# A change to a kernel

A Trainium2 kernel in raw Bass. Each change is traced through the code before it is run; then its result is given, and at the end why.

## The inputs

From the reference program:

~~~python
kernel_name = 'mk_early_fusion_d2_tok_img768_r4_841083'
~~~

The reference program's inputs, by name, type and shape:

~~~text
x: float32 [64, 3, 64, 64]
txt: float32 [64, 32, 192]
L0_tok_conv_w: float32 [192, 3, 16, 16]
L0_tok_conv_b: float32 [192]
L0_tok_pos_table: float32 [1024, 192]
L0_attn_ln1_w: float32 [192]
L0_attn_ln1_b: float32 [192]
L0_attn_ln2_w: float32 [192]
L0_attn_ln2_b: float32 [192]
L0_attn_decay: float32 [192]
L0_attn_first: float32 [192]
L0_attn_Wk_a: float32 [192, 192]
L0_attn_Wv_a: float32 [192, 192]
L0_attn_Wr_a: float32 [192, 192]
L0_attn_Wo_a: float32 [192, 192]
L0_attn_Wk_f: float32 [768, 192]
L0_attn_Wv_f: float32 [192, 768]
L0_attn_Wr_f: float32 [192, 192]
L0_ffn_w_fc: float32 [768, 192]
L0_ffn_b_fc: float32 [768]
L0_ffn_w_proj: float32 [192, 768]
L0_ffn_b_proj: float32 [192]
L0_ffn_alpha_e: float32 [3]
L0_ffn_alpha_r: float32 [3]
L1_attn_w_in: float32 [576, 192]
L1_attn_w_out: float32 [192, 192]
L1_ffn_router_w: float32 [8, 192]
L1_ffn_w1: float32 [8, 512, 192]
L1_ffn_w2: float32 [8, 192, 512]
~~~

## The kernel

This version passes the check below. Parts that the changes do not touch are left out, as marked.

~~~python
from contextlib import ExitStack
import numpy as np
import concourse.bass as bass
from concourse import mybir
F32 = mybir.dt.float32
BF16 = mybir.dt.bfloat16
U32 = mybir.dt.uint32
I32 = mybir.dt.int32
ALU = mybir.AluOpType
ACT = mybir.ActivationFunctionType
AX = mybir.AxisListType
RMAX = bass.bass_isa.ReduceOp.max
RADD = bass.bass_isa.ReduceOp.add
P = 128
B, T, C = 64, 48, 192
TP, TX = 16, 32
HC = C // 2
NG, GB = 8, 8
GT = GB * T
NT = 3 * NG
# ... lines 21 to 23 left out
ROWS = GB + GB // 2
TS = T + 1
EPS = 1e-5
NEG = -1e38
NH, DH = 12, 16
MAGIC = 12582912.0
EMBEDS, RATIOS = (96, 144, 192), (2, 3, 4)
NE, ID = 8, 512
# ... lines 32 to 37 stand in the diff
NP = B // 2
PP = 112
NS = NP // 2
SETW = 2 * NH * T
class Straight:
    def __init__(self, sem):
        self.sem, self.n = sem, 0
    def on(self, eng):
        self.eng = eng
        return self
    def did(self, ins):
        self.n += 1
        ins.then_inc(self.sem, 1)
    def settle(self):
        self.eng.wait_ge(self.sem, self.n)
class Steps:
    def __init__(self, eng, sem, per=0):
        self.eng, self.sem, self.per, self.base, self.n = eng, sem, per, 0, 0
    def turn(self, i):
        assert self.n in (0, self.per)
        self.base, self.n = i * self.per, 0
    def did(self, ins):
        self.n += 1
        ins.then_inc(self.sem, 1)
    def settle(self):
        self.eng.wait_ge(self.sem, self.base + self.n)
    def end(self):
        assert self.n == self.per, (self.n, self.per)
def bcast(ap, n, at):
    v = ap.unsqueeze(at)
    shape = list(v.shape)
    shape[at] = n
    return v.broadcast_to(shape)
def program(nc, a, out, X_rows, Y_rows):
    ctx = ExitStack()
    with ctx:
        def sb(name, shape, dt=F32, scope=ctx):
            return scope.enter_context(nc.sbuf_tensor(name, shape, dt))
        def sem(name):
            return ctx.enter_context(nc.semaphore(name))
# ... lines 78 to 87 left out
                    def _(gp):
                        for x in self.all:
                            gp.sem_clear(x)
                self.scope.close()
        PS = ctx.enter_context(nc.psum_tensor("PS", [P, 8, 512], F32))
        straight = Straight(sem("straight"))
        passed = sem("passed")
        H = sb("H", [P, NT, C])
        ident = sb("ident", [P, P])
        identb = sb("identb", [P, P], BF16)
        neghalf = sb("neghalf", [P, 16])
        stat = sb("stat", [P, 3, 6])
        mv = sb("mv", [P, 3, 2])
        varp = sb("varp", [P, 3])
        rstd = sb("rstd", [P, 3])
        def norm(v, steps, src, dst, var_ready, rstd_ready, count, ready=None, meanwhile=None):
# ... lines 104 to 114 left out
            for j in range(3):
                ins = v.tensor_scalar(dst[:, j, :], src[:, j, :], mv[:, j, 0:1], rstd[:, j:j + 1],
# ... lines 117 to 121 left out
        def rsqrt(g, var_ready, rstd_ready, count):
            g.wait_ge(var_ready, count)
            g.tensor_tensor(out=rstd[:, :], in0=varp[:, :], in1=neghalf[:, 0:3],
                            op=ALU.pow).then_inc(rstd_ready, 1)
# ... lines 126 to 128 left out
        with att:
            SC = sb("SC", [P, 24], F32, att)
# ... lines 131 to 134 left out
            with stage:
# ... lines 136 to 138 left out
                with real:
                    Q = sb("Qf", [HC, 2, B * T], F32, real)
                    K = sb("Kf", [HC, 2, B * T], F32, real)
# ... lines 142 to 148 left out
                score_maximum(nc, straight, sem, sb, PS, SC, Qp, Kp, Qs, Ks)
                softmax_rows(nc, straight, passed, sem, sb, PS, SC, Qp, Kp, Qs, Ks, E, RS)
                CTX = sb("CTX", [P, NP, C], F32, stage)
                context(nc, straight, passed, sem, sb, PS, SC, identb, E, RS, Vi, CTX)
                Y = E[:, 0:4, :].rearrange("p a n -> p (a n)").rearrange("p (j c) -> p j c", c=C)
                R = E[:, 4:8, :].rearrange("p a n -> p (a n)").rearrange("p (j c) -> p j c", c=C)
                project_out(nc, straight, passed, sem, sb, PS, SC, H, identb, norm, rsqrt, CTX, wout, Y, R)
                batch_norm(nc, straight, sem, sb, PS, SC, H, ident, neghalf, Y, R)
        moe = ExitStack()
# ... lines 158 to 171 stand in the diff
    scope = ExitStack()
    with scope:
        def sb(name, shape, dt=F32):
            return sb_(name, shape, dt, scope)
# ... lines 176 to 207 left out
        with nc.Block() as block:
            @block.sync
            def _(sp):
                def load(dst, src):
                    sp.dma_start(dst, src).then_inc(s["weights"], 16)
# ... lines 213 to 221 left out
            NW = 9
# ... lines 223 to 232 left out
            def _(v):
# ... lines 234 to 317 left out
                def largest(g, behind):
# ... lines 319 to 439 left out
def seen(eng, held):
    eng.sem_inc(held, 1)
# ... lines 442 to 444 left out
        self.v, self.st, self.t = v, steps, table
    def col(self, k):
        return self.t[:, k:k + 1]
    def op(self, dst, src, s1, s2, op0, op1=None):
# ... lines 449 to 460 left out
        def sb(name, shape, dt=F32):
            return sb_(name, shape, dt, scope)
# ... lines 463 to 482 left out
            def _(gp):
                gp.wait_ge(s["maxes"], 1)
                gp.partition_all_reduce(MX[:, 8:13], MX[:, 0:5], P, RMAX).then_inc(s["all"], 1)
            @block.scalar
            def _(act):
                act.wait_ge(s["scales"], 1)
                for n, X, f in ((HC, K, F_K), (PP, V, F_V)):
                    act.activation(X[0:n, :, :], X[0:n, :, :], ACT.Identity, scale=SC[0:n, f:f + 1],
                                   bias=SC[0:n, 17:18]).then_inc(s["steps"], 1)
# ... lines 492 to 527 left out
    for slot in range(2):
# ... lines 529 to 563 left out
    for src, dst in ((Qp, Qs), (Kp, Ks)):
# ... lines 565 to 573 left out
            def _(sp):
                stage_all(sp, Qp, Kp, Qs, Ks, s)
            @block.tensor
            def _(pe):
                all_scores(pe, PS, Qs, Ks, s)
            @block.gpsimd
            def _(gp):
                gp.wait_ge(s["maxes"], 1)
                gp.partition_all_reduce(m[:, 3:4], m[:, 0:1], P, RMAX).then_inc(s["all"], 1)
# ... lines 583 to 587 left out
                loop = Steps(v, s["loop_dve"], 4)
# ... lines 589 to 614 left out
        def sb(name, shape, dt=F32):
            return sb_(name, shape, dt, scope)
# ... lines 617 to 623 left out
            def _(sp):
                stage_all(sp, Qp, Kp, Qs, Ks, s)
            @block.tensor
            def _(pe):
                all_scores(pe, PS, Qs, Ks, s)
# ... lines 629 to 692 left out
        def sb(name, shape, dt=F32):
            return sb_(name, shape, dt, scope)
# ... lines 695 to 715 left out
            def _(gp):
                gp.wait_ge(s["maxes"], 1)
                gp.partition_all_reduce(m[:, 2:3], m[:, 0:1], P, RMAX).then_inc(s["all"], 1)
# ... lines 719 to 761 left out
                def turned(g):
                    for q in range(4):
                        act.wait_ge(s["turned"], g * 4 + q + 1)
                        act.activation(AT[0:PP, q, :], PS[0:PP, q, :].bitcast(BF16)[:, 0:6 * PP], ACT.Identity
                                       ).then_inc(s["at"], 1)
# ... lines 767 to 782 left out
                loop = Steps(v, s["loop_dve"], 1)
# ... lines 784 to 821 left out
        def sb(name, shape, dt=F32):
            return sb_(name, shape, dt, scope)
# ... lines 824 to 828 left out
        hx = sb("hx", [P, 3, C])
        hn = sb("hn7", [P, 3, C])
        m = sb("m7", [P, 4])
        LOOP = 10
        with nc.Block() as block:
            @block.gpsimd
            def _(gp):
                with gp.Fori(0, NG) as g:
                    rsqrt(gp, s["var"], s["rstd"], g + 1)
                gp.wait_ge(s["maxes"], 1)
                gp.partition_all_reduce(m[:, 2:3], m[:, 0:1], P, RMAX).then_inc(s["all"], 1)
# ... lines 840 to 897 left out
                loop = Steps(v, s["loop_dve"], LOOP)
# ... lines 899 to 936 left out
def batch_norm(nc, straight, sem, sb_, PS, SC, H, ident, neghalf, Y, R):
    scope = ExitStack()
    with scope:
        def sb(name, shape, dt=F32):
            return sb_(name, shape, dt, scope)
        s = {n: sem("p8_" + n) for n in ("ones", "r", "mean", "centred", "square", "var", "vard", "column",
                                         "columns_in", "pow", "diag", "spread", "maxes", "all")}
        ones = sb("ones8", [P, P])
        SQ = sb("SQ", [P, NT, C])
        vr = sb("vr", [P, C])
        one = sb("one8", [HC, P])
# ... lines 948 to 950 left out
        with nc.Block() as block:
# ... lines 952 to 961 left out
            def _(act):
                for k in range(NQ):
                    act.wait_ge(s["centred"], k + 1)
                    act.activation(SQ[:, k * QT:(k + 1) * QT, :], R[:, k * QT:(k + 1) * QT, :], ACT.Square
                                   ).then_inc(s["square"], 1)
# ... lines 967 to 985 left out
            def _(v):
# ... lines 987 to 1018 left out
                sc.inverse(16, S_RN)
                st.did(v.tensor_scalar(R[:, :, :], R[:, :, :], SC[:, 16:17], MAGIC, ALU.mult, ALU.add))
                st.settle()
                st.did(v.tensor_scalar(R[:, :, :], R[:, :, :], -MAGIC, SC[:, S_RN:S_RN + 1], ALU.add, ALU.mult))
# ... lines 1023 to 1069 stand in the diff
                def load(dst, src):
                    sp.dma_start(dst, src).then_inc(s["weights"], 16)
                load(rw[:, :, :], a["router"])
# ... lines 1073 to 1281 stand in the diff
    st.did(v.tensor_scalar(imp[:, 0, :], imp[:, 1, :], -1.0, 1.0 - 0.9, ALU.add, ALU.mult))
    st.did(v.tensor_tensor(SEL[:, :, :], ONE[:, 0, :, :], ONE[:, 1, :, :], ALU.add))
    st.settle()
    st.did(v.tensor_scalar(imp[:, 0, :], imp[:, 0, :], 1.0, 0.01, ALU.add, ALU.add))
# ... lines 1286 to 1302 left out
        st.did(v.tensor_reduce(GK[:, k, :], PK[:, k, :, :], AX.X, ALU.add))
    st.settle()
def experts(nc, straight, passed, sem, sb_, PS, ident, W1, W2, PR, ONE, imp, GK, blocks, X_rows, Y_rows):
    scope = ExitStack()
# ... lines 1307 to 1359 stand in the diff
                    pe.wait_ge(s["xT"], b + 1)
                    for c in range(2):
                        mm = pe.matmul(PS[:, 2 + par, :], xT[:, par, c, :],
                                       W1[:, bass.ds(e * 2 + c, 1), :].rearrange("p a n -> p (a n)"),
                                       start=c == 0, stop=c == 1)
                    mm.then_inc(s["up"], 1)
                def turn_hidden(b, par):
                    pe.wait_ge(s["silu"], b + 1)
                    for m in range(4):
                        mm = pe.transpose(PS[:, 4 + par, m * P:(m + 1) * P], h[:, par, m * P:(m + 1) * P],
                                          ident[:, :])
                    mm.then_inc(s["h_turned"], 1)
# ... lines 1372 to 1378 stand in the diff
                                       start=m == 0, stop=m == 3)
# ... lines 1380 to 1397 stand in the diff
                    act.wait_ge(s["turned"], b + 1)
                    if not static(b) or b >= 2:
                        act.wait_ge(s["up"], b - 1)
                    act.activation(xT[:, par, :, :], PS[0:HC, par, 0:2 * P].rearrange("p (c n) -> p c n", c=2),
                                   ACT.Copy).then_inc(s["xT"], 1)
                def silu(b, par, n):
                    act.wait_ge(s["up"], b + 1)
                    if not static(b) or b >= 2:
                        act.wait_ge(s["h_turned"], b - 1)
                    act.activation(h[:, par, :], PS[:, 2 + par, :], ACT.Silu).then_inc(s["silu"], 1)
                def step(b, par, n):
                    silu(b - 1, 1 - par, n)
                    taken(b, par, n)
# ... lines 1411 to 1417 left out
                with act.Fori(2, (NBLK - 1) // 2) as i:
                    for par in range(2):
                        step(i * 2 + par, par, i)
                step(NBLK - 1, 0, NBLK // 2)
# ... lines 1422 to 1449 stand in the diff
        s = {n: sem("p11_" + n) for n in ["rows%d" % q for q in range(NQ)] + ["added", "stored"]}
        yk = sb_("yk", [P, 2, NT, C], F32, scope)
        with nc.Block() as block:
            @block.sync
            def _(sp):
                for q in range(NQ):
                    for k in range(2):
                        r = slice(q * QT, (q + 1) * QT)
                        sp.dma_start(yk[:, k, r, :], Y_rows[k * B * T:(k + 1) * B * T, :].rearrange(
                            "(p t) c -> p t c", p=P)[:, r, :]).then_inc(s["rows%d" % q], 16)
# ... lines 1460 to 1465 left out
            def _(v):
                for q in range(NQ):
                    v.wait_ge(s["rows%d" % q], 32)
                    for k in range(2):
                        for t in range(q * QT, (q + 1) * QT):
                            ins = v.scalar_tensor_tensor(H[:, t, :], yk[:, k, t, :], GK[:, k, t:t + 1], H[:, t, :],
# ... lines 1472 to 1474 left out
def embed_and_mix(nc, straight, passed, a, sem, sb_, PS, H, ident, identb, neghalf, norm, rsqrt):
    scope = ExitStack()
    with scope:
        def sb(name, shape, dt=F32):
            return sb_(name, shape, dt, scope)
# ... lines 1480 to 1495 left out
        x0 = sb("x0", [P, 3, C])
        hck = sb("hck", [P, 3, C])
        x0k = sb("x0k", [P, 3, C])
        hn = sb("hn", [P, 3, C])
        hT = sb("hT", [HC, 2, GT])
# ... lines 1501 to 1504 left out
        A = sb("A", [P, 1 + 2 * ROWS * TS])
# ... lines 1506 to 1519 left out
        x1 = sb("x1", [P, 3, C])
# ... lines 1521 to 1524 left out
        def rows(ps):
            return ps.rearrange("p k (r t) -> p (k r) t", t=64)
# ... lines 1527 to 1537 left out
        NW = 9
        NORM_DVE, FRONT_DVE, BACK_DVE = 15, 14, 7
        with nc.Block() as block:
            @block.sync
            def _(sp):
                def load(dst, src):
                    sp.dma_start(dst, src).then_inc(s["weights"], 16)
# ... lines 1545 to 1611 left out
            def _(pe):
# ... lines 1613 to 1645 left out
                def project(g):
                    pe.wait_ge(s["y"], g * 2 + 2)
                    for j, (Y, r0, nr) in enumerate(((YP, 0, 8), (YX, 0, 4), (YX, 4, 4))):
                        Y = Y[:, :, :]
# ... lines 1650 to 1716 left out
                def load(dst, src):
                    act.dma_start(dst, src).then_inc(s["weights"], 16)
# ... lines 1719 to 1828 left out
                loop = Steps(v, s["loop_dve"], FRONT_DVE)
                back = Steps(v, s["back_dve"], BACK_DVE)
                norms = Steps(v, s["norm_dve"], NORM_DVE)
# ... lines 1832 to 1904 left out
                    v.tensor_tensor(x1[:, :, :], tiles(psT), x0k[:, :, :], ALU.add).then_inc(s["x1"], 1)
# ... lines 1906 to 1993 left out
    rows = [nc.dram_tensor(n, shape, F32, kind="Internal").ap()
            for n, shape in (("x_rows", (NE * ROOM, C + 1)), ("y_rows", (2 * B * T, C)))]
# ... lines 1996 to 2002 left out
~~~

## The check

Each version is built for the chip and then run in the instruction-level simulator with its race detector on. The run must end, and the outputs must be finite and agree with the reference within bounds. A version can fail by a data race, a semaphore race, a deadlock, NaN or inf, wrong values, a read of memory that it has not written, or a refusal by the build. The simulator fills memory that was never written with NaN and refuses most reads of bytes that still belong to an earlier tile.

## Change 1, to the kernel above

~~~diff
--- before.py
+++ after.py
@@ -32,6 +32,8 @@
 NQ = 4
 QT = NT // NQ
 ROOM = B * T + P
+NX = 4
+CHOICES = 2 * NT
 NOWHERE = float(1 << 20)
 NBLK = 2 * B * T // P + NE - 1
 QMAX = 127.0
@@ -158,14 +160,14 @@
         with moe:
             GK = sb("GK", [P, 2, NT], F32, moe)
             blocks = {"expert": sb("block_expert", [P, NBLK], I32, moe),
-                      "row": sb("block_row", [P, NBLK], I32, moe),
-                      "void": sb("block_void", [P, NBLK], F32, moe)}
+                      "from": sb("rows_from", [P, NBLK], U32, moe),
+                      "to": sb("rows_to", [P, NBLK], U32, moe)}
             PR = sb("PR", [P, NT, NE], F32, moe)
             ONE = sb("ONE", [P, 2, NT, NE], F32, moe)
             imp = sb("imp", [P, 2, NE], F32, moe)
             W1 = sb("W1", [HC, NE * 2, ID], F32, moe)
             W2 = sb("W2", [P, NE * 4, C], F32, moe)
-            route(nc, straight, passed, a, sem, sb, PS, H, ident, norm, rsqrt, W1, W2, PR, ONE, imp, blocks, X_rows)
+            route(nc, straight, passed, a, sem, sb, PS, H, ident, neghalf, W1, W2, PR, ONE, imp, blocks, X_rows)
             experts(nc, straight, passed, sem, sb, PS, ident, W1, W2, PR, ONE, imp, GK, blocks, X_rows, Y_rows)
             combine(nc, sem, sb, H, GK, Y_rows, out)
 def ffn_and_project(nc, straight, passed, a, sem, sb_, PS, H, ident, norm, rsqrt, Q, K, V, MX, SC, Qp, Kp):
@@ -1023,47 +1025,51 @@
                 st.settle()
                 st.did(v.tensor_tensor(H[:, :, :], H[:, :, :], R[:, :, :], ALU.add))
                 st.settle()
-def route(nc, straight, passed, a, sem, sb_, PS, H, ident, norm, rsqrt, W1, W2, PR, ONE, imp, blocks, X_rows):
+def route(nc, straight, passed, a, sem, sb_, PS, H, ident, neghalf, W1, W2, PR, ONE, imp, blocks, X_rows):
     scope = ExitStack()
     with scope:
         def sb(name, shape, dt=F32):
             return sb_(name, shape, dt, scope)
-        s = {n: sem("p9_" + n) for n in ("weights", "var", "rstd", "norm", "turned", "xs", "kept", "logits",
-                                         "shifted", "exp", "norm_dve", "loop_dve", "part", "importance",
-                                         "experts", "ids", "chosen", "ranks", "slots", "pads", "sent")}
+        s = {n: sem("p9_" + n) for n in ("weights", "var", "rstd", "applied", "turned", "xs", "logits", "shifted",
+                                         "exp", "part", "importance", "experts", "chosen", "ranks", "lanes",
+                                         "places", "marks", "listed", "rows")}
         rw = sb("rw", [HC, 2, NE])
         iota8 = sb("iota8", [P, NE])
+        rev8 = sb("rev8", [P, NE])
         tri = sb("tri", [P, P])
         ones = sb("ones9", [P, P])
+        trib = sb("trib", [P, P], BF16)
+        onesb = sb("onesb", [P, P], BF16)
         number = sb("number", [P, NBLK])
+        along = sb("along", [P, P])
         lane = sb("lane", [P, 1])
-        home = sb("home", [P, 2, NT])
-        hx = sb("hx9", [P, 3, C])
-        hn = sb("hn9", [P, 3, C])
-        xs = sb("xs9", [HC, 2, GT])
-        lg = sb("lg", [P, 3, NE])
-        ex = sb("ex9", [P, 3, NE])
-        pg = sb("pg", [P, 3, NE])
-        t3 = sb("t3", [P, 3, 3])
-        top = sb("top", [P, 3, 8])
-        idx = sb("idx", [P, 3, 8], U32)
-        idf = sb("idf", [P, 3, 2])
-        one = sb("one9", [P, 2, 3, NE])
-        sel = sb("sel", [P, 3, NE])
-        end = sb("end", [P, 4, NE])
-        off = sb("off", [P, 3, NE])
-        pick = sb("pick", [P, 2, 3, NE])
-        slf = sb("slf", [P, 2, 3])
-        slots = sb("slots", [P, 2, NT], U32)
-        XR = sb("XR", [P, 2, NT, C + 1])
-        pad = sb("pad", [P, C + 1])
-        padf = sb("padf", [P, NE])
-        pads = sb("pads", [P, NE], U32)
+        order = sb("order", [P, CHOICES])
+        carry = sb("carry", [P, NE, NT])
+        stat = sb("stat9", [P, NT, 6])
+        mv = sb("mv9", [P, NT, 2])
+        varp = sb("varp9", [P, NT])
+        rstd = sb("rstd9", [P, NT])
+        shift = sb("shift9", [P, NT])
+        X = sb("X9", [P, NT, C])
+        xs = sb("xs9", [HC, 2, 2, GT])
+        lg = sb("lg", [P, NT, NE])
+        t1 = sb("t9", [P, 6, NT])
+        cand = sb("cand", [P, NT, NE])
+        rest = sb("rest", [P, NT, NE])
+        sel = sb("sel", [P, NT, NE], BF16)
+        upto = sb("upto", [P, NE, NT])
+        off = sb("off", [P, NT, NE])
+        pick = sb("pick", [P, 2, NT, NE])
+        slot = sb("slot", [P, 3, CHOICES])
         nb = sb("nb", [P, 4, NE])
         own = sb("own", [P, NBLK, NE])
-        bt = sb("bt", [P, 4, NBLK])
-        NORM, LOOP = 7, 23
-        NW = 6
+        bt = sb("bt", [P, 6, NBLK])
+        A = sb("A9", [P, CHOICES, P], BF16)
+        Bm = sb("B9", [P, CHOICES, 2, NBLK], BF16)
+        marks = sb("marks", [P, CHOICES, NBLK])
+        NW = 7
+        HALF = NT // 2
+        CH = CHOICES // 4
         with nc.Block() as block:
             @block.sync
             def _(sp):
@@ -1073,209 +1079,204 @@
                 load(iota8[:, :], a["iota8"].to_broadcast([P, NE]))
                 load(tri[:, :], a["tri"])
                 load(number[:, :], a["blocks"].to_broadcast([P, NBLK]))
-                load(home[:, :, :], a["home"])
+                load(along[:, :], a["lane"].rearrange("p o -> o p").to_broadcast([P, P]))
                 load(lane[:, :], a["lane"])
+                load(order[:, :], a["lane"].rearrange("p o -> o p")[:, 1:CHOICES + 1].to_broadcast([P, CHOICES]))
                 sp.dma_start(W1[:, :, :], a["w1"]).then_inc(s["experts"], 16)
                 sp.dma_start(W2[:, :, :], a["w2"]).then_inc(s["experts"], 16)
+                x_dst = X_rows.rearrange("r c -> (r c)")[0:B * T * C].rearrange("(p t c) -> p t c", p=P, c=C)
+                for q in range(NQ):
+                    r = slice(q * QT, (q + 1) * QT)
+                    sp.wait_ge(s["applied"], (q + 1) * QT)
+                    sp.dma_start(x_dst[:, r, :], X[:, r, :]).then_inc(s["rows"], 16)
+                sp.wait_ge(s["rows"], 16 * NQ)
                 sp.wait_ge(s["experts"], 32)
             @block.gpsimd
             def _(gp):
-                rsqrt(gp, s["var"], s["rstd"], 1)
-                rsqrt(gp, s["var"], s["rstd"], 2)
-                gp.wait_ge(s["ids"], 1)
-                for g in range(NG):
-                    if g == NG - 1:
-                        gp.wait_ge(s["part"], 1)
-                        gp.partition_all_reduce(imp[:, 1, :], imp[:, 0, :], P, RADD).then_inc(s["importance"], 1)
-                    gp.wait_ge(s["kept"], g * 2 + 2)
-                    gp.wait_ge(s["slots"], g + 1)
-                    for t in range(g * 3, g * 3 + 3):
-                        for k in range(2):
-                            gp.indirect_dma_start(X_rows, bass.IndirectOffsetOnAxis(slots[:, k, t:t + 1], 0),
-                                                  XR[:, k, t, :], None).then_inc(s["sent"], 16)
-                        if t == g * 3 and g + 2 < NG:
-                            rsqrt(gp, s["var"], s["rstd"], g + 3)
-                gp.wait_ge(s["pads"], 1)
-                for e in range(NE):
-                    gp.indirect_dma_start(X_rows, bass.IndirectOffsetOnAxis(pads[:, e:e + 1], 0), pad[:, :],
-                                          None).then_inc(s["sent"], 16)
-                gp.wait_ge(s["sent"], 16 * (2 * NT + NE))
+                for q in range(NQ):
+                    gp.wait_ge(s["var"], q + 1)
+                    gp.tensor_tensor(out=rstd[:, q * QT:(q + 1) * QT], in0=varp[:, q * QT:(q + 1) * QT],
+                                     in1=neghalf[:, 0:QT], op=ALU.pow).then_inc(s["rstd"], 1)
+                gp.wait_ge(s["part"], 1)
+                gp.partition_all_reduce(imp[:, 1, :], imp[:, 0, :], P, RADD).then_inc(s["importance"], 1)
             @block.tensor
             def _(pe):
                 def turn(g):
-                    pe.wait_ge(s["norm"], g * 3 + 3)
+                    pe.wait_ge(s["applied"], g * 3 + 3)
+                    if g >= 2:
+                        pe.wait_ge(s["xs"], g * 2 - 2)
                     for c in range(2):
                         for j in range(3):
-                            mm = pe.transpose(PS[0:HC, c, j * P:(j + 1) * P], hn[:, j, c * HC:(c + 1) * HC],
-                                              ident[:, :])
+                            mm = pe.transpose(PS[0:HC, 2 * (g % 2) + c, j * P:(j + 1) * P],
+                                              X[:, g * 3 + j, c * HC:(c + 1) * HC], ident[:, :])
                     mm.then_inc(s["turned"], 1)
                 def logits(g):
                     pe.wait_ge(s["xs"], g * 2 + 2)
-                    if not (isinstance(g, int) and g == 0):
-                        pe.wait_ge(s["shifted"], g)
                     for j in range(3):
                         for c in range(2):
-                            mm = pe.matmul(PS[:, 2, j * NE:(j + 1) * NE], xs[:, c, j * P:(j + 1) * P], rw[:, c, :],
-                                           start=c == 0, stop=c == 1)
+                            t = g * 3 + j
+                            mm = pe.matmul(PS[:, 4, t * NE:(t + 1) * NE], xs[:, g % 2, c, j * P:(j + 1) * P],
+                                           rw[:, c, :], start=c == 0, stop=c == 1, skip_group_check=True)
                     mm.then_inc(s["logits"], 1)
-                def ranks(g):
-                    pe.wait_ge(s["chosen"], g + 1)
-                    for n, w in enumerate((tri, ones)):
-                        mm = pe.matmul(PS[:, 3 + n, 0:3 * NE], w[:, :], sel[:, :, :].rearrange("p j e -> p (j e)"),
-                                       start=True, stop=True)
-                    mm.then_inc(s["ranks"], 1)
                 pe.wait_ge(s["weights"], 16 * NW)
-                pe.wait_ge(s["ids"], 1)
                 turn(0)
-                logits(0)
-                with pe.Fori(0, NG - 1) as g:
-                    turn(g + 1)
-                    ranks(g)
-                    logits(g + 1)
-                ranks(NG - 1)
+                for g in range(NG):
+                    if g + 1 < NG:
+                        turn(g + 1)
+                    logits(g)
+                pe.wait_ge(s["chosen"], 2)
+                for n, w in enumerate((trib, onesb)):
+                    mm = pe.matmul(PS[:, 5 + n, 0:NT * NE], w[:, :], sel[:, :, :].rearrange("p j e -> p (j e)"),
+                                   start=True, stop=True)
+                mm.then_inc(s["ranks"], 1)
+                for k in range(CHOICES):
+                    if k % CH == 0:
+                        pe.wait_ge(s["marks"], 3 * (k // CH) + 3)
+                    mm = pe.matmul(PS[:, 7, 0:2 * NBLK], A[:, k, :], Bm[:, k, :, :].rearrange("p w b -> p (w b)"),
+                                   start=k == 0, stop=k == CHOICES - 1)
+                mm.then_inc(s["listed"], 1)
             @block.scalar
             def _(act):
-                def turned(g):
+                def apply(q):
+                    act.wait_ge(s["shifted"], q + 1)
+                    for t in range(q * QT, (q + 1) * QT):
+                        act.activation(X[:, t, :], H[:, t, :], ACT.Identity, scale=rstd[:, t:t + 1],
+                                       bias=shift[:, t:t + 1]).then_inc(s["applied"], 1)
+                def evict(g):
                     act.wait_ge(s["turned"], g + 1)
+                    if g >= 2:
+                        act.wait_ge(s["logits"], g - 1)
                     for c in range(2):
-                        act.activation(xs[:, c, :], PS[0:HC, c, 0:GT], ACT.Copy).then_inc(s["xs"], 1)
-                def keep(g):
-                    for k in range(2):
-                        act.activation(XR[:, k, bass.ds(g * 3, 3), 0:C], hn[:, :, :], ACT.Copy
-                                       ).then_inc(s["kept"], 1)
-                def exponentials(g):
-                    act.wait_ge(s["shifted"], g + 1)
-                    act.activation(ex[:, :, :], lg[:, :, :], ACT.Exp).then_inc(s["exp"], 1)
-                turned(0)
-                keep(0)
-                with act.Fori(0, NG - 1) as g:
-                    exponentials(g)
-                    turned(g + 1)
-                    keep(g + 1)
-                exponentials(NG - 1)
+                        act.activation(xs[:, g % 2, c, :], PS[0:HC, 2 * (g % 2) + c, 0:GT], ACT.Copy
+                                       ).then_inc(s["xs"], 1)
+                apply(0)
+                for q in range(NQ):
+                    if q + 1 < NQ:
+                        apply(q + 1)
+                    for g in (2 * q, 2 * q + 1):
+                        evict(g)
+                for h in range(2):
+                    act.wait_ge(s["shifted"], NQ + h + 1)
+                    act.activation(PR[:, h * HALF:(h + 1) * HALF, :], lg[:, h * HALF:(h + 1) * HALF, :], ACT.Exp
+                                   ).then_inc(s["exp"], 1)
             @block.vector
             def _(v):
                 st = straight.on(v)
-                st.did(v.memset(pad[:, 0:C], 0.0))
-                st.did(v.memset(pad[:, C:C + 1], NOWHERE))
+                def one(ins):
+                    st.did(ins)
+                    st.settle()
+                def stats(q):
+                    ts = range(q * QT, (q + 1) * QT)
+                    for t in ts:
+                        st.did(v.bn_stats(stat[:, t, :], H[:, t, :]))
+                    st.settle()
+                    for t in ts:
+                        st.did(v.bn_aggr(mv[:, t, :], stat[:, t, :]))
+                    st.settle()
+                    r = slice(q * QT, (q + 1) * QT)
+                    v.tensor_scalar(varp[:, r], mv[:, r, 1], EPS, None, ALU.add).then_inc(s["var"], 1)
+                def shifts(q):
+                    r = slice(q * QT, (q + 1) * QT)
+                    v.wait_ge(s["rstd"], q + 1)
+                    v.scalar_tensor_tensor(shift[:, r], mv[:, r, 0], -1.0, rstd[:, r], ALU.mult, ALU.mult
+                                           ).then_inc(s["shifted"], 1)
+                stats(0)
+                for q in range(NQ):
+                    if q + 1 < NQ:
+                        stats(q + 1)
+                    shifts(q)
+                v.wait_ge(s["weights"], 16 * NW)
                 st.did(v.memset(ones[:, :], 1.0))
-                v.wait_ge(s["weights"], 16 * NW)
-                st.did(v.tensor_scalar(end[:, 0, :], iota8[:, :], float(ROOM), None, ALU.mult))
-                st.settle()
-                v.tensor_copy(XR[:, :, :, C], home[:, :, :]).then_inc(s["ids"], 1)
-                norms = Steps(v, s["norm_dve"], NORM)
-                loop = Steps(v, s["loop_dve"], LOOP)
-                def rows(g):
-                    norms.turn(g)
-                    if not (isinstance(g, int) and g == 0):
-                        v.wait_ge(s["turned"], g)
-                        v.wait_ge(s["kept"], g * 2)
-                        seen(v, passed)
-                    norms.did(v.tensor_scalar(hx[:, :, :], H[:, bass.ds(g * 3, 3), :], 1.0, None, ALU.mult))
-                    norms.settle()
-                    norm(v, norms, hx, hn, s["var"], s["rstd"], g + 1, s["norm"])
-                    norms.end()
-                def choose(g, last=False):
-                    loop.turn(g)
-                    v.wait_ge(s["logits"], g + 1)
-                    z = PS[:, 2, 0:3 * NE].rearrange("p (j e) -> p j e", e=NE)
-                    loop.did(v.tensor_reduce(t3[:, 0, :], z, AX.X, ALU.max))
-                    loop.settle()
-                    v.tensor_tensor(lg[:, :, :], z, bcast(t3[:, 0, :], NE, 2), ALU.subtract
-                                    ).then_inc(s["shifted"], 1)
-                    v.wait_ge(s["exp"], g + 1)
-                    loop.did(v.tensor_reduce(t3[:, 1, :], ex[:, :, :], AX.X, ALU.add))
-                    loop.settle()
-                    loop.did(v.reciprocal(t3[:, 2, :], t3[:, 1, :]))
-                    loop.settle()
-                    loop.did(v.tensor_tensor(pg[:, :, :], ex[:, :, :], bcast(t3[:, 2, :], NE, 2), ALU.mult))
-                    loop.settle()
-                    seen(v, passed)
-                    for j in range(3):
-                        loop.did(v.max(top[:, j, :], pg[:, j, :]))
-                    loop.did(v.tensor_scalar(PR[:, bass.ds(g * 3, 3), :], pg[:, :, :], 1.0, None, ALU.mult))
-                    loop.settle()
-                    if last:
-                        v.tensor_reduce(imp[:, 0, :], PR[:, :, :].rearrange("p t e -> p e t"), AX.X, ALU.add
-                                        ).then_inc(s["part"], 1)
-                    seen(v, passed)
-                    for j in range(3):
-                        loop.did(v.max_index(idx[:, j, :], top[:, j, :], pg[:, j, :]))
-                    loop.settle()
-                    loop.did(v.tensor_copy(idf[:, :, :], idx[:, :, 0:2]))
-                    loop.settle()
+                st.did(v.memset(onesb[:, :], 1.0))
+                st.did(v.tensor_copy(trib[:, :], tri[:, :]))
+                st.did(v.memset(carry[:, :, :], 1.0))
+                st.did(v.tensor_scalar(rev8[:, :], iota8[:, :], -1.0, float(NE), ALU.mult, ALU.add))
+                st.settle()
+                one(v.memset(carry[:, :, 0:1], 0.0))
+                def largest(dst, src, h):
+                    one(v.tensor_reduce(dst, src, AX.X, ALU.max))
+                def choose(h):
+                    r = slice(h * HALF, (h + 1) * HALF)
+                    v.wait_ge(s["logits"], 4 * h + 4)
+                    z = PS[:, 4, r.start * NE:r.stop * NE].rearrange("p (t e) -> p t e", e=NE)
+                    one(v.tensor_reduce(t1[:, 0, r], z, AX.X, ALU.max))
+                    v.tensor_tensor(lg[:, r, :], z, bcast(t1[:, 0, r], NE, 2), ALU.subtract).then_inc(s["shifted"], 1)
+                    v.wait_ge(s["exp"], h + 1)
+                    one(v.tensor_reduce(t1[:, 1, r], PR[:, r, :], AX.X, ALU.add))
+                    one(v.reciprocal(t1[:, 2, r], t1[:, 1, r]))
+                    one(v.tensor_tensor(PR[:, r, :], PR[:, r, :], bcast(t1[:, 2, r], NE, 2), ALU.mult))
+                    src = PR
                     for k in range(2):
-                        loop.did(v.tensor_tensor(one[:, k, :, :], bcast(iota8[:, :], 3, 1),
-                                                 idf[:, :, k:k + 1].broadcast_to([P, 3, NE]), ALU.is_equal))
-                    loop.settle()
-                    v.tensor_tensor(sel[:, :, :], one[:, 0, :, :], one[:, 1, :, :], ALU.add
-                                    ).then_inc(s["chosen"], 1)
-                    loop.did(v.tensor_scalar(ONE[:, :, bass.ds(g * 3, 3), :], one[:, :, :, :], 1.0, None, ALU.mult))
-                    v.wait_ge(s["ranks"], g + 1)
-                    for j in range(3):
-                        loop.did(v.tensor_tensor(end[:, j + 1, :], end[:, j, :], PS[:, 4, j * NE:(j + 1) * NE],
-                                                 ALU.add))
-                        loop.settle()
-                    loop.did(v.tensor_tensor(off[:, :, :], end[:, 0:3, :],
-                                             PS[:, 3, 0:3 * NE].rearrange("p (j e) -> p j e", e=NE), ALU.add))
-                    loop.settle()
-                    loop.did(v.tensor_copy(end[:, 0, :], end[:, 3, :]))
-                    for k in range(2):
-                        loop.did(v.tensor_tensor(pick[:, k, :, :], one[:, k, :, :], off[:, :, :], ALU.mult))
-                    loop.settle()
-                    loop.did(v.tensor_reduce(slf[:, :, :], pick[:, :, :, :], AX.X, ALU.add))
-                    loop.settle()
-                    v.tensor_scalar(slots[:, :, bass.ds(g * 3, 3)], slf[:, :, :], 1.0, None, ALU.mult
-                                    ).then_inc(s["slots"], 1)
-                    loop.end()
-                rows(0)
-                with v.Fori(0, NG - 1) as g:
-                    rows(g + 1)
-                    choose(g)
-                choose(NG - 1, last=True)
-                st.did(v.scalar_tensor_tensor(padf[:, :], lane[:, 0:1].broadcast_to([P, NE]), 1.0, end[:, 0, :],
-                                              ALU.mult, ALU.add))
-                st.settle()
-                v.tensor_copy(pads[:, :], padf[:, :]).then_inc(s["pads"], 1)
-                st.did(v.scalar_tensor_tensor(nb[:, 1, :], iota8[:, :], -float(ROOM), end[:, 0, :], ALU.mult,
+                        one(v.tensor_reduce(t1[:, 3, r], src[:, r, :], AX.X, ALU.max))
+                        one(v.tensor_tensor(cand[:, r, :], src[:, r, :], bcast(t1[:, 3, r], NE, 2), ALU.is_equal))
+                        one(v.tensor_tensor(cand[:, r, :], cand[:, r, :], bcast(rev8[:, :], HALF, 1), ALU.mult))
+                        one(v.tensor_reduce(t1[:, 4, r], cand[:, r, :], AX.X, ALU.max))
+                        one(v.tensor_tensor(ONE[:, k, r, :], bcast(rev8[:, :], HALF, 1), bcast(t1[:, 4, r], NE, 2),
+                                            ALU.is_equal))
+                        if k == 0:
+                            one(v.scalar_tensor_tensor(rest[:, r, :], ONE[:, 0, r, :], -2.0, PR[:, r, :], ALU.mult,
+                                                       ALU.add))
+                            src = rest
+                    v.tensor_tensor(sel[:, r, :], ONE[:, 0, r, :], ONE[:, 1, r, :], ALU.add).then_inc(s["chosen"], 1)
+                choose(0)
+                choose(1)
+                v.tensor_reduce(imp[:, 0, :], PR[:, :, :].rearrange("p t e -> p e t"), AX.X, ALU.add
+                                ).then_inc(s["part"], 1)
+                v.wait_ge(s["ranks"], 1)
+                within = PS[:, 5, 0:NT * NE].rearrange("p (t e) -> p t e", e=NE)
+                total = PS[:, 6, 0:NT * NE].rearrange("p (t e) -> p e t", e=NE)
+                st.did(v.tensor_copy(rest[:, :, :], PS[:, 6, 0:NT * NE].rearrange("p (t e) -> p t e", e=NE)))
+                st.did(v.tensor_copy(pick[:, 0, :, :].rearrange("p t e -> p (t e)").rearrange(
+                    "p (e t) -> p e t", t=NT), total))
+                st.settle()
+                st.did(v.tensor_tensor_scan(upto[:, :, :].rearrange("p e t -> p (e t)"),
+                                            carry[:, :, :].rearrange("p e t -> p (e t)"),
+                                            pick[:, 0, :, :].rearrange("p t e -> p (t e)"), 0.0, ALU.mult, ALU.add))
+                st.did(v.tensor_tensor(off[:, :, :], within, rest[:, :, :], ALU.subtract))
+                st.settle()
+                st.did(v.tensor_scalar(nb[:, 0, :], upto[:, :, NT - 1], 1.0 / P, (P - 1) / P - 0.5 + 0.5 / P, ALU.mult,
+                                       ALU.add))
+                st.did(v.tensor_tensor(off[:, :, :], off[:, :, :], upto[:, :, :].rearrange("p e t -> p t e"), ALU.add))
+                st.settle()
+                one(v.tensor_scalar(nb[:, 1, :], nb[:, 0, :], MAGIC, -MAGIC, ALU.add, ALU.add))
+                one(v.tensor_tensor_scan(nb[:, 2, :], ones[:, 0:NE], nb[:, 1, :], 0.0, ALU.mult, ALU.add))
+                one(v.tensor_tensor(nb[:, 3, :], nb[:, 2, :], nb[:, 1, :], ALU.subtract))
+                one(v.tensor_scalar(nb[:, 3, :], nb[:, 3, :], float(P), None, ALU.mult))
+                one(v.tensor_tensor(off[:, :, :], off[:, :, :], bcast(nb[:, 3, :], NT, 1), ALU.add))
+                for k in range(2):
+                    st.did(v.tensor_tensor(pick[:, k, :, :], ONE[:, k, :, :], off[:, :, :], ALU.mult))
+                st.settle()
+                one(v.tensor_reduce(slot[:, 0, :], pick[:, :, :, :].rearrange("p k t e -> p (k t) e"), AX.X, ALU.add))
+                one(v.tensor_scalar(slot[:, 1, :], slot[:, 0, :], 1.0 / P, 0.5 / P - 0.5, ALU.mult, ALU.add))
+                one(v.tensor_scalar(slot[:, 1, :], slot[:, 1, :], MAGIC, -MAGIC, ALU.add, ALU.add))
+                one(v.scalar_tensor_tensor(slot[:, 2, :], slot[:, 1, :], -float(P), slot[:, 0, :], ALU.mult, ALU.add))
+                for q in range(4):
+                    r = slice(q * CH, (q + 1) * CH)
+                    one(v.tensor_tensor(marks[:, r, :], bcast(slot[:, 1, r], NBLK, 2), bcast(number[:, :], CH, 1),
+                                        ALU.is_equal))
+                    v.tensor_tensor(A[:, r, :], bcast(slot[:, 2, r], P, 2), bcast(along[:, :], CH, 1), ALU.is_equal
+                                    ).then_inc(s["marks"], 1)
+                    v.tensor_scalar(Bm[:, r, 0, :], marks[:, r, :], lane[:, 0:1], None, ALU.mult
+                                    ).then_inc(s["marks"], 1)
+                    v.tensor_tensor(Bm[:, r, 1, :], marks[:, r, :], bcast(order[:, r], NBLK, 2), ALU.mult
+                                    ).then_inc(s["marks"], 1)
+                one(v.tensor_tensor(own[:, :, :], bcast(number[:, :], NE, 2), bcast(nb[:, 2, :], NBLK, 1), ALU.is_ge))
+                one(v.tensor_reduce(bt[:, 0, :], own[:, :, :], AX.X, ALU.add))
+                one(v.tensor_scalar(blocks["expert"][:, :], bt[:, 0, :], float(NE - 1), None, ALU.min))
+                v.wait_ge(s["listed"], 1)
+                high, low = PS[:, 7, 0:NBLK], PS[:, 7, NBLK:2 * NBLK]
+                st.did(v.tensor_scalar(bt[:, 0, :], low, NT + 0.5, None, ALU.is_ge))
+                st.did(v.tensor_scalar(bt[:, 1, :], low, 0.5, NOWHERE, ALU.is_lt, ALU.mult))
+                st.did(v.tensor_scalar(bt[:, 2, :], high, float(NT), -1.0, ALU.mult, ALU.add))
+                st.settle()
+                one(v.tensor_tensor(bt[:, 2, :], bt[:, 2, :], low, ALU.add))
+                st.did(v.scalar_tensor_tensor(bt[:, 3, :], bt[:, 0, :], -float(NT), bt[:, 2, :], ALU.mult, ALU.add))
+                st.did(v.scalar_tensor_tensor(bt[:, 4, :], bt[:, 0, :], float(B * T - NT), bt[:, 2, :], ALU.mult,
                                               ALU.add))
                 st.settle()
-                st.did(v.tensor_scalar(nb[:, 0, :], nb[:, 1, :], 1.0 / P, (P - 1) / P - 0.5 + 0.5 / P, ALU.mult,
-                                       ALU.add))
-                st.settle()
-                st.did(v.tensor_scalar(nb[:, 1, :], nb[:, 0, :], MAGIC, None, ALU.add))
-                st.settle()
-                st.did(v.tensor_scalar(nb[:, 0, :], nb[:, 1, :], -MAGIC, None, ALU.add))
-                st.settle()
-                st.did(v.tensor_tensor_scan(nb[:, 2, :], ones[:, 0:NE], nb[:, 0, :], 0.0, ALU.mult, ALU.add))
-                st.settle()
-                st.did(v.tensor_tensor(nb[:, 3, :], nb[:, 2, :], nb[:, 0, :], ALU.subtract))
-                st.did(v.tensor_tensor(own[:, :, :], bcast(number[:, :], NE, 2), bcast(nb[:, 2, :], NBLK, 1),
-                                       ALU.is_ge))
-                st.settle()
-                st.did(v.tensor_reduce(bt[:, 0, :], own[:, :, :], AX.X, ALU.add))
-                st.settle()
-                st.did(v.tensor_scalar(bt[:, 3, :], bt[:, 0, :], float(NE), None, ALU.is_equal))
-                st.did(v.tensor_scalar(bt[:, 1, :], bt[:, 0, :], float(NE - 1), None, ALU.min))
-                st.settle()
-                st.did(v.tensor_copy(blocks["expert"][:, :], bt[:, 1, :]))
-                st.did(v.tensor_scalar(blocks["void"][:, :], bt[:, 3, :], NOWHERE, None, ALU.mult))
-                st.did(v.tensor_tensor(own[:, :, :], bcast(iota8[:, :], NBLK, 1), bcast(bt[:, 1, :], NE, 2),
-                                       ALU.is_equal))
-                st.settle()
-                st.did(v.tensor_tensor(own[:, :, :], own[:, :, :], bcast(nb[:, 3, :], NBLK, 1), ALU.mult))
-                st.settle()
-                st.did(v.tensor_reduce(bt[:, 2, :], own[:, :, :], AX.X, ALU.add))
-                st.did(v.tensor_scalar(bt[:, 3, :], bt[:, 3, :], -float(P), float(P), ALU.mult, ALU.add))
-                st.settle()
-                st.did(v.tensor_tensor(bt[:, 2, :], number[:, :], bt[:, 2, :], ALU.subtract))
-                st.settle()
-                st.did(v.tensor_tensor(bt[:, 2, :], bt[:, 2, :], bt[:, 3, :], ALU.mult))
-                st.settle()
-                st.did(v.scalar_tensor_tensor(bt[:, 2, :], bt[:, 1, :], float(ROOM), bt[:, 2, :], ALU.mult,
-                                              ALU.add))
-                st.settle()
-                st.did(v.tensor_copy(blocks["row"][:, :], bt[:, 2, :]))
+                st.did(v.tensor_scalar(blocks["from"][:, :], bt[:, 3, :], 0.0, None, ALU.max))
+                st.did(v.tensor_tensor(blocks["to"][:, :], bt[:, 4, :], bt[:, 1, :], ALU.add))
+                st.settle()
                 v.wait_ge(s["importance"], 1)
 def choice_weights(v, st, imp, PR, ONE, GK, tmp):
     SEL, G, den, PK = tmp
@@ -1307,53 +1308,54 @@
     with scope:
         def sb(name, shape, dt=F32):
             return sb_(name, shape, dt, scope)
-        s = {n: sem("p10_" + n) for n in ("x0", "x1", "turned", "xT", "up", "silu", "h_turned", "hT", "down", "y",
-                                          "place", "y_out0", "y_out1")}
-        xb = sb("xb", [P, 2, C + 1])
+        s = {n: sem("p10_" + n) for n in (*["x%d" % k for k in range(NX)], "turned", "xT", "up", "silu", "h_turned", "hT", "down", "y",
+                                          "y_out0", "y_out1")}
+        xb = sb("xb", [P, NX, C])
         weighing = (sb("SEL", [P, NT, NE]), sb("G", [P, NT, NE]), sb("den", [P, NT]), sb("PK", [P, 2, NT, NE]))
-        placef = sb("placef", [P, 2])
-        place = sb("place", [P, 2], U32)
         xT = sb("xT10", [HC, 2, 2, P])
         h = sb("h10", [P, 2, ID])
         hT = sb("hT10", [P, 2, ID])
         yb = sb("yb", [P, 2, C])
         def steps(eng, step, first, last):
             for b in range(first):
-                step(b, b % 2, b // 2)
-            with eng.Fori(first // 2, last // 2) as i:
-                for par in range(2):
-                    step(i * 2 + par, par, i)
+                step(b, b % NX, b // NX)
+            with eng.Fori(first // NX, last // NX) as i:
+                for k in range(NX):
+                    step(i * NX + k, k, i)
             for b in range(last, NBLK):
-                step(b, b % 2, b // 2)
+                step(b, b % NX, b // NX)
         def static(b):
             return isinstance(b, int)
         with nc.Block() as block:
-            @block.sync
-            def _(sp):
-                def load(b, par, n):
-                    if not static(b) or b >= 2:
-                        sp.wait_ge(s["turned"], b - 1)
-                        sp.wait_ge(s["place"], b - 1)
-                    row = sp.value_load(blocks["row"][0:1, bass.ds(b, 1)], min_val=0, max_val=NE * ROOM - P)
-                    sp.dma_start(xb[:, par, :], X_rows[bass.ds(row, P), :]).then_inc(s["x%d" % par], 16)
-                steps(sp, load, 2, NBLK - 1)
             @block.gpsimd
             def _(gp):
-                def store(b, par, n):
-                    gp.wait_ge(s["y"], b * 2 + 2)
-                    seen(gp, passed)
-                    gp.indirect_dma_start(Y_rows, bass.IndirectOffsetOnAxis(place[:, par:par + 1], 0),
-                                          yb[:, par, :], None, bounds_check=2 * B * T - 1, oob_is_err=False
-                                          ).then_inc(s["y_out%d" % par], 16)
-                steps(gp, store, 2, NBLK - 1)
+                x_src = X_rows.rearrange("r c -> (r c)")[0:B * T * C].rearrange("(r c) -> r c", c=C)
+                def gather(b):
+                    if b >= NX:
+                        gp.wait_ge(s["turned"], b - NX + 1)
+                    gp.indirect_dma_start(xb[:, b % NX, :], None, x_src,
+                                          bass.IndirectOffsetOnAxis(blocks["from"][:, b:b + 1], 0)
+                                          ).then_inc(s["x%d" % (b % NX)], 16)
+                def store(b):
+                    gp.wait_ge(s["y"], b + 1)
+                    gp.indirect_dma_start(Y_rows, bass.IndirectOffsetOnAxis(blocks["to"][:, b:b + 1], 0),
+                                          yb[:, b % 2, :], None, bounds_check=2 * B * T - 1, oob_is_err=False
+                                          ).then_inc(s["y_out%d" % (b % 2)], 16)
+                for b in range(NX):
+                    gather(b)
+                for b in range(NBLK):
+                    if b + NX < NBLK:
+                        gather(b + NX)
+                    store(b)
                 for par in range(2):
                     gp.wait_ge(s["y_out%d" % par], 16 * ((NBLK + 1 - par) // 2))
             @block.tensor
             def _(pe):
-                def turn(b, par, n):
-                    pe.wait_ge(s["x%d" % par], n * 16 + 16)
+                def turn(b, k, n):
+                    par = k % 2
+                    pe.wait_ge(s["x%d" % k], n * 16 + 16)
                     for c in range(2):
-                        mm = pe.transpose(PS[0:HC, par, c * P:(c + 1) * P], xb[:, par, c * HC:(c + 1) * HC],
+                        mm = pe.transpose(PS[0:HC, par, c * P:(c + 1) * P], xb[:, k, c * HC:(c + 1) * HC],
                                           ident[:, :])
                     mm.then_inc(s["turned"], 1)
                 def up(b, par, e):
@@ -1372,7 +1374,7 @@
                 def down(b, par, e):
                     pe.wait_ge(s["hT"], b + 1)
                     if not static(b) or b >= 2:
-                        pe.wait_ge(s["y"], b * 2 - 2)
+                        pe.wait_ge(s["y"], b - 1)
                     for m in range(4):
                         mm = pe.matmul(PS[:, 6 + par, 0:C], hT[:, par, m * P:(m + 1) * P],
                                        W2[:, bass.ds(e * 4 + m, 1), :].rearrange("p a n -> p (a n)"),
@@ -1380,18 +1382,19 @@
                     mm.then_inc(s["down"], 1)
                 def expert(b):
                     return pe.value_load(blocks["expert"][0:1, bass.ds(b, 1)], min_val=0, max_val=NE - 1)
-                def step(b, par, n):
+                def step(b, k, n):
+                    par = k % 2
                     following = expert(b + 1) if not static(b) or b + 1 < NBLK else None
                     turn_hidden(b, par)
                     if following is not None:
                         up(b + 1, 1 - par, following)
                     if not static(b) or b + 2 < NBLK:
-                        turn(b + 2, par, n + 1)
+                        turn(b + 2, (k + 2) % NX, n + (k + 2) // NX)
                     down(b, par, expert(b))
                 turn(0, 0, 0)
                 turn(1, 1, 0)
                 up(0, 0, expert(0))
-                steps(pe, step, 2, NBLK - 3)
+                steps(pe, step, NX, NBLK - 3)
             @block.scalar
             def _(act):
                 def taken(b, par, n):
@@ -1422,28 +1425,18 @@
                 silu(NBLK - 1, 0, NBLK // 2)
             @block.vector
             def _(v):
-                def places(b, par, n):
-                    v.wait_ge(s["x%d" % par], n * 16 + 16)
-                    if not static(b) or b >= 2:
-                        v.wait_ge(s["y"], b * 2 - 2)
-                    v.tensor_tensor(placef[:, par:par + 1], xb[:, par, C:C + 1], blocks["void"][:, bass.ds(b, 1)],
-                                    ALU.add).then_inc(s["place"], 1)
-                def step(b, par, n):
+                def step(b, k, n):
+                    par = k % 2
                     v.wait_ge(s["h_turned"], b + 1)
                     if not static(b) or b >= 2:
                         v.wait_ge(s["down"], b - 1)
                     v.tensor_copy(hT[:, par, :], PS[:, 4 + par, :]).then_inc(s["hT"], 1)
-                    if not static(b) or b + 1 < NBLK:
-                        places(b + 1, 1 - par, n + par)
                     v.wait_ge(s["down"], b + 1)
                     if not static(b) or b >= 2:
-                        v.wait_ge(s["y_out%d" % par], n * 16)
+                        v.wait_ge(s["y_out%d" % par], (2 * n + k // 2) * 16)
                     v.tensor_copy(yb[:, par, :], PS[:, 6 + par, 0:C]).then_inc(s["y"], 1)
-                    v.wait_ge(s["place"], b + 1)
-                    v.tensor_copy(place[:, par:par + 1], placef[:, par:par + 1]).then_inc(s["y"], 1)
-                places(0, 0, 0)
                 choice_weights(v, straight.on(v), imp, PR, ONE, GK, weighing)
-                steps(v, step, 2, NBLK - 1)
+                steps(v, step, NX, NBLK - 3)
 def combine(nc, sem, sb_, H, GK, Y_rows, out):
     scope = ExitStack()
     with scope:
~~~

### Trace

1. Hunks in order.
- Constants: `NX = 4`, `CHOICES = 48`.
- `blocks`: `"row"` and `"void"` become U32 `"from"` and `"to"`; `route` takes `neghalf` in place of `norm, rsqrt`.
- `route` buffers: the semaphore set `p9_*`, `X9`, `xs9`, `A9`, `B9`, `marks`, bf16 `trib`, `onesb`, `sel`; `NW = 7`.
- `route` sync and gpsimd: loads of `along` and `order`, X stores counted by `rows`; pow on four slices.
- `route` tensor: banks 0-3 for transposes, 4 for all logits, 5 and 6 for ranks, 7 for lists. Scalar and vector are rewritten without hardware loops.
- `experts`: `xb` has four slots on `x0..x3`, gathers move to gpsimd, `place` goes, `y` counts one per block, `steps` runs in fours.

2. Sizes. NT=24, QT=6, HALF=12, CH=12, NBLK=48+7=55. The large new tiles per partition are X9 18432, A9 12288, B9 10560, marks 10560 and xs9 6144 bytes. With W1 32768, W2 24576 and H 18432 the printed tiles stay far below 208 KiB, and XR (37056) leaves. Semaphores: p9 goes from 21 to 19, p10 from 13 to 14.

3. Weights. The loads are rw, iota8, tri, number, along, lane and order, which is 7, and `NW = 7`; tensor and vector both wait for 112. `order` takes lane entries 1..48, so a choice k carries k+1 if lane holds 0..127, as its former use in the pad slots implies.

4. Normalisation. `stats(q)` settles bn_stats before bn_aggr, and bn_aggr before `varp`. Pool waits `var` q+1 and writes `rstd`; `shifts(q)` waits `rstd` q+1. ACT waits `shifted` q+1, then six activations raise `applied` to 6(q+1). `neghalf[:, 0:QT]` is 6 of 16 columns. Output is rstd·H − mean·rstd, which is correct.

5. Could PE and ACT deadlock? PE runs turn(0), turn(1), logits(0), turn(2), logits(1) and so on. turn(2) needs `applied` 9 and `xs` 2: ACT does apply(0), apply(1), evict(0). evict(2) needs `turned` 3 and `logits` 1, both already issued in that order. turn(7) needs `applied` 24 and `xs` 12; evict(5) precedes, after apply(3). DVE enters choose(0) only after all four shifts. No cycle forms. Banks alternate as 2·(g%2)+c, so ACT reading pair 0/1 never meets PE writing it: turn(g) waits `xs` 2g−2.

6. Bank 4. `choose(0)` waits `logits` 4 and reads columns 0-95 of `PS[:, 4, ...]`; PE's logits(4..7) write columns 96-191 of the same bank, and no wait on `shifted` remains in `logits`. Can they meet? The bytes are disjoint, and `start` clears bits rather than data, so values survive. The Trainium skill's PSUM page says any two engines on one bank and quadrant in the same cycle collide, even on disjoint columns. No semaphore forbids that here, so this place stays open.

7. How close are they in time? logits(4) needs evict(4), which ACT issues after evict(3) and six activations of apply(3). With two pointer operands each activation is roughly 0.4-0.5 us, so logits(4) comes over 2 us after evict(3). logits(3) follows evict(3), and the two DVE reads of 96 elements then take about half a microsecond. DVE's preceding memsets come after shifts(3), while ACT still has apply(2)'s tail and the evictions. Overlap is unlikely by these estimates, though unordered by semaphore.

8. Selection. `rev8` is 8..1; the equality mask times `rev8`, then max, gives the first maximum, and ONE follows. `rest = PR − 2·ONE` removes it. Every dependent DVE instruction goes through `one`. PR is written by ACT and read after `exp` h+1. The PE ranks wait for `chosen` 2, later than the settled `trib` and `onesb`.

9. Slots. `carry` is 0 at t=0, so the scan restarts at each expert. off = within − total + upto, an exclusive rank if `tri` is strict, as the old zero-based slots require. Each tensor_tensor takes one PSUM input at most (`within` against SBUF `rest`). Block count: 0 gives 0.496→0, 128 gives 1.496→1, 129 gives 1.504→2. Slot division: 127→0.496→0, 128→0.504→1. `MAGIC, -MAGIC` now sit in one instruction; VectorE computes in FP32, so the first add should still round.

10. Lists. Four chunks raise `marks` by 3 each; PE waits 3, 6, 9, 12 before k=0, 12, 24, 36. Bank 7 holds 110 columns. A and Bm hold 0/1, lane ≤127 and order ≤48, all exact in bf16, and each slot has at most one choice. high·24−1+low gives p·24+k. For k≥24, `from` subtracts 24 and `to` adds 3072−24. An empty place gives −1: `from` clamps to 0, `to` becomes 1048575, dropped by `bounds_check`. `low` is the only PSUM input in its tensor_tensor.

11. DRAM. `x_dst` places token p·24+t at that row, `x_src` reads the same flat view, and sync waits `rows` 64 before its block ends. Y rows agree with combine's `(p t)`. All gather indices lie in 0..3071, so xb is never filled from unwritten rows.

12. Expert trips. PE and DVE both use steps(4, 52): blocks 0-3, Fori 1..12 for 4-51, then 52-54. turn(b+2) at b=2 uses slot 0, n=1, waiting x0≥32. gather(4) waits `turned` 1; gather(54) waits 51 for slot 2. One gather per slot is in flight. At b=6, n=1, k=2: DVE waits y_out0 ≥ (2+1)·16=48, the three earlier even stores. `down(b)` waits `y` b−1, meaning bank 6+par was copied for b−2. store(b) waits `y` b+1.

13. Is the gpsimd order safe? Before store(b) stands gather(b+4), waiting `turned` b+1. turn(b) is in PE step b−2, ahead of down(b−2), so it never needs store(b). The final waits are 28·16 and 27·16, matching 28 even and 27 odd blocks.

14. Weighing. Arithmetic, counts and buffers close. The riskiest access is DVE's read of bank 4 beside the later logits. The bytes are disjoint, and the six activations of apply(3) before evict(4) keep the accesses apart in time, but no semaphore closes it. A bank conflict is the rival forecast; a pass is more likely.

Verdict before the run: it passes the check (chance of passing: 66 in 100).

### Result

The version failed with a data race.

~~~text
PsumBankConflict: PSUM bank conflict (core 0): DVE READ(PS) and the earlier PE WRITE(PS) both use PSUM bank 4, partitions 0-31, and nothing orders them: the earlier instruction is PE instruction #4062 and engine DVE is only synchronized with PE instructions through #4050.
Prior Instruction I-5475 :  PE Matmult out=[dt.float32@PS_set+2160:[[4096, 128], [1, 8]]] in=[dt.float32@rw_set+8:[[16, 96], [1, 8]], dt.float32@xs9_set+640:[[1536, 96], [1, 128]]] start_tensor_calc=False stop_tensor_calc=True tile_size=(128, 128) tile_position=(0, 0)  update:S[p9_logits]++1
Current Instruction I-5712 : DVE TensorReduce wait:S[p9_logits]>=4 out=[dt.float32@t9_set:[[144, 128], [1, 12]]] in=[dt.float32@PS_set+2048:[[4096, 128], [8, 12], [1, 8]]] op=AluOpType.max axis=AxisListType.X  update:S[straight]++1
~~~

## Trying a fix

Step 6 found this. Offset 2160 is bank 4, column 112, token tile 14: the last matmul of logits(4), PE #4062. The DVE max in choose(0) waits only for `logits` 4, through #4050. Each half needs its own bank; bank 5 stays idle until `chosen` 2.

~~~diff
--- before.py
+++ after.py
@@ -1116,5 +1116,5 @@
                         for c in range(2):
                             t = g * 3 + j
-                            mm = pe.matmul(PS[:, 4, t * NE:(t + 1) * NE], xs[:, g % 2, c, j * P:(j + 1) * P],
+                            mm = pe.matmul(PS[:, 4 + g // 4, t * NE:(t + 1) * NE], xs[:, g % 2, c, j * P:(j + 1) * P],
                                            rw[:, c, :], start=c == 0, stop=c == 1, skip_group_check=True)
                     mm.then_inc(s["logits"], 1)
@@ -1199,5 +1199,5 @@
                     r = slice(h * HALF, (h + 1) * HALF)
                     v.wait_ge(s["logits"], 4 * h + 4)
-                    z = PS[:, 4, r.start * NE:r.stop * NE].rearrange("p (t e) -> p t e", e=NE)
+                    z = PS[:, 4 + h, r.start * NE:r.stop * NE].rearrange("p (t e) -> p t e", e=NE)
                     one(v.tensor_reduce(t1[:, 0, r], z, AX.X, ALU.max))
                     v.tensor_tensor(lg[:, r, :], z, bcast(t1[:, 0, r], NE, 2), ALU.subtract).then_inc(s["shifted"], 1)
~~~

Logits 0-3 go to bank 4 and 4-7 to bank 5, so choose(0) reads a bank that PE no longer writes, and choose(1) waits for all eight groups. The rank matmul reuses bank 5 only after `chosen` 2, which follows both DVE reads there. No semaphore, count or space changes. The remaining risk is a fault hidden behind the first, in the list arithmetic or the new expert loop; their counts closed in the trace. Chance of passing: 82 in 100.

The patched version passed the check.

The pass confirms that the bank split removes the reported conflict and that nothing behind it fails the check; the patched version was not run on a chip. It cures the fault with no added wait, so `choose(0)` may still overlap the later logits. It gives up keeping all logits in one bank. "Each half needs its own bank" is too strong: a PE wait for `shifted` 5 before `logits(4)` would also supply the order.

## Why change 1 failed

The rule that decides the case comes from the message: accesses by two engines to one PSUM bank on the same partitions need an order. The Trainium skill's PSUM page agrees, disjoint columns included. Before the change, `pe.wait_ge(s["shifted"], g)` held each later write behind the DVE reads of the logits bank. By that page an overlap on a chip raises `PSUM_COLLISION` and mostly corrupts the read; no chip run shows whether these two overlap.

The trace in hindsight. Step 6 found the pair and the lost `shifted` wait: "No semaphore forbids that here, so this place stays open". Step 7 then went wrong. It set durations against a missing order, "Overlap is unlikely by these estimates, though unordered by semaphore", and step 14 let that decide. The stated check fails a version on a data race, whatever the estimated gap, so step 6's finding had already decided the case.

The code shows the gap: after `logits(3)` and up to `logits(4)`, PE waits only on `applied` and `xs`. Neither depends on `choose(0)` having read bank 4; the waits on `chosen` and `marks` come after the last `logits`.

Step 8 overstates "Every dependent DVE instruction goes through `one`": the `lg` subtract and `sel` use their own `then_inc`, with ACT and PE as consumers. No fault follows.

To carry over. When a wait between two engines is removed while both still use one PSUM bank, check that each access by one is ordered against every access by the other to that bank in the same 32-partition quadrant. Here the reader of the first part had no order against the later writes. Disjoint columns and estimated time gaps do not supply that order.
